# Q/K rotary stage of the projection phase: one of the four products moves from GPSIMD to VectorE, reading PSUM directly, with double-buffered product tiles and re-counted semaphores

A Trainium2 kernel in raw Bass, reviewed for correctness before it was run.

## The reference

~~~python
import numpy as np
import jax
import jax.numpy as jnp
def _softmax(x, axis=-1):
    return jax.nn.softmax(x, axis=axis)
def _gelu(x):
    return jax.nn.gelu(x, approximate=True)
def _silu(x):
    return jax.nn.silu(x)
def _sigmoid(x):
    return jax.nn.sigmoid(x)
def _layernorm(x, axis=-1, eps=1e-05):
    m = jnp.mean(x, axis=axis, keepdims=True)
    v = jnp.var(x, axis=axis, keepdims=True)
    return (x - m) / jnp.sqrt(v + eps)
def _scatter_add(tgt, idx, src, axis=0):
    return tgt.at[idx].add(src)
def _segment_sum(src, seg, n):
    return jax.ops.segment_sum(src, seg, n)
kernel_name = 'mk_decoder_preln_d1_seqx_r2_f0b5b6'
def setup_inputs(seed: int=0):
    np.random.seed(seed)
    _w = jnp.asarray
    def _rec_inputs():
        import jax
        import jax.numpy as jnp
        _rk = jax.random.key(seed)
        x = 7.22e-05 + 1 * jax.random.normal(jax.random.fold_in(_rk, 1), (2, 2048, 512), jnp.float32)
        _lenS = 2048 - jax.random.randint(jax.random.fold_in(_rk, 7), (2,), 0, max(1, 2048 // 4) + 1, jnp.int32)
        _lenS2 = 77 - jax.random.randint(jax.random.fold_in(_rk, 8), (2,), 0, max(1, 77 // 4) + 1, jnp.int32)
        _ctx_1024P = jax.random.normal(jax.random.fold_in(_rk, 11), (2, 16, 512), jnp.float32)
        _ctx_1024c = jax.random.dirichlet(jax.random.fold_in(_rk, 511), 0.3 * jnp.ones((16,), jnp.float32), (2, 77))
        _ctx_1024t = jnp.einsum('bsk,bkd->bsd', _ctx_1024c, _ctx_1024P)
        _ctx_1024t = _ctx_1024t * jax.lax.rsqrt(jnp.mean(jnp.square(_ctx_1024t)) + 1e-12) * 0.953939
        ctx_1024 = -4.77421e-07 + 0.031248 * (_ctx_1024t + 0.3 * jax.random.normal(jax.random.fold_in(_rk, 611), (2, 77, 512), jnp.float32))
        return (x, ctx_1024)
    x, ctx_1024 = _rec_inputs()
    def _L0_attn_setup():
        import jax, jax.numpy as jnp
        import numpy as np
        B, S, D, H = (4, 1024, 512, 16)
        DK = D // H
        def apply_rope(x, pos, inv_freq):
            sincos = pos[:, :, None].astype(jnp.float32) * inv_freq
            sin = jnp.repeat(jnp.sin(sincos), 2, axis=-1)[:, None]
            cos = jnp.repeat(jnp.cos(sincos), 2, axis=-1)[:, None]
            x_rot = jnp.stack([-x[..., 1::2], x[..., ::2]], axis=-1).reshape(x.shape)
            return x * cos + x_rot * sin
        key = jax.random.key(seed)
        ks = jax.random.split(key, 5)
        scale = 1.0 / np.sqrt(D)
        x = jax.random.normal(ks[0], (B, S, D), dtype=jnp.float32)
        W_q = jax.random.normal(ks[1], (D, D), dtype=jnp.float32) * scale
        W_k = jax.random.normal(ks[2], (D, D), dtype=jnp.float32) * scale
        W_v = jax.random.normal(ks[3], (D, D), dtype=jnp.float32) * scale
        W_o = jax.random.normal(ks[4], (D, D), dtype=jnp.float32) * scale
        return {'x': x, 'W_q': W_q, 'W_k': W_k, 'W_v': W_v, 'W_o': W_o}
    _L0_attn_all = _L0_attn_setup()
    _L0_attn_in = {k: v for k, v in _L0_attn_all.items() if k in ('W_q', 'W_k', 'W_v', 'W_o')}
    del _L0_attn_all
    def _L0_xattn_setup():
        import jax, jax.numpy as jnp
        import numpy as np
        E, T, H, F = (8, 512, 512, 2048)
        key = jax.random.key(seed)
        k1, k2, k3 = jax.random.split(key, 3)
        x = jax.random.normal(k1, (E, T, H), dtype=jnp.float32)
        w1 = jax.random.normal(k2, (E, F, H), dtype=jnp.float32) * (1.0 / np.sqrt(H))
        w2 = jax.random.normal(k3, (E, F, H), dtype=jnp.float32) * (1.0 / np.sqrt(F))
        return {'x': x, 'w1': w1, 'w2': w2}
    _L0_xattn_all = _L0_xattn_setup()
    _L0_xattn_in = {k: v for k, v in _L0_xattn_all.items() if k in ()}
    del _L0_xattn_all
    def _L0_ffn_setup():
        import jax, jax.numpy as jnp
        import numpy as np
        MAX_VAL = 100.0
        key = jax.random.key(seed)
        k1, k2, k3 = jax.random.split(key, 3)
        B, S, D_IN, D_OUT = (4, 4096, 512, 512)
        x = jax.random.normal(k1, (B, S, D_IN), dtype=jnp.float32)
        weights = jax.random.normal(k2, (D_OUT, D_IN), dtype=jnp.float32)
        scale = jnp.ones((D_OUT,), dtype=jnp.float32)
        bias = jax.random.normal(k3, (D_OUT,), dtype=jnp.float32)
        return {'x': x, 'weights': weights, 'scale': scale, 'bias': bias}
    _L0_ffn_all = _L0_ffn_setup()
    _L0_ffn_in = {k: v for k, v in _L0_ffn_all.items() if k in ('weights', 'scale', 'bias')}
    del _L0_ffn_all
    return {'x': x, 'ctx_1024': ctx_1024, 'L0_attn_W_q': _L0_attn_in['W_q'], 'L0_attn_W_k': _L0_attn_in['W_k'], 'L0_attn_W_v': _L0_attn_in['W_v'], 'L0_attn_W_o': _L0_attn_in['W_o'], 'L0_ffn_weights': _L0_ffn_in['weights'], 'L0_ffn_scale': _L0_ffn_in['scale'], 'L0_ffn_bias': _L0_ffn_in['bias']}
def reference(x, ctx_1024, L0_attn_W_q, L0_attn_W_k, L0_attn_W_v, L0_attn_W_o, L0_ffn_weights, L0_ffn_scale, L0_ffn_bias):
    import jax
    import jax.numpy as jnp
    def _L0_attn_ref(x, W_q, W_k, W_v, W_o):
        import jax, jax.numpy as jnp
        import numpy as np
        B, S, D, H = (4, 1024, 512, 16)
        DK = D // H
        def apply_rope(x, pos, inv_freq):
            sincos = pos[:, :, None].astype(jnp.float32) * inv_freq
            sin = jnp.repeat(jnp.sin(sincos), 2, axis=-1)[:, None]
            cos = jnp.repeat(jnp.cos(sincos), 2, axis=-1)[:, None]
            x_rot = jnp.stack([-x[..., 1::2], x[..., ::2]], axis=-1).reshape(x.shape)
            return x * cos + x_rot * sin
        b, s, _ = x.shape
        pos = jnp.arange(s)[None, :]
        inv_freq = 1.0 / 10000.0 ** (jnp.arange(0, DK, 2, dtype=jnp.float32) / DK)
        def proj(W):
            return (x @ W.T).reshape(b, s, H, DK).transpose(0, 2, 1, 3)
        Q = apply_rope(proj(W_q), pos, inv_freq)
        K = apply_rope(proj(W_k), pos, inv_freq)
        V = proj(W_v)
        scores = jnp.einsum('bhqd,bhkd->bhqk', Q, K) / jnp.sqrt(jnp.float32(DK))
        attn = jax.nn.softmax(scores, axis=-1)
        out = jnp.einsum('bhqk,bhkd->bhqd', attn, V)
        out = out.transpose(0, 2, 1, 3).reshape(b, s, D)
        return out @ W_o.T
    def _L0_xattn_ref(x, w1, w2):
        import jax, jax.numpy as jnp
        import numpy as np
        E, T, H, F = (8, 512, 512, 2048)
        h = jnp.einsum('eth,efh->etf', x, w1)
        g = jax.nn.gelu(h, approximate=True)
        out = jnp.einsum('etf,efh->eth', g, w2)
        return out
    def _L0_ffn_ref(x, weights, scale, bias):
        import jax, jax.numpy as jnp
        import numpy as np
        MAX_VAL = 100.0
        w = (weights >= 0.0).astype(x.dtype) * 2.0 - 1.0
        y = jnp.einsum('bsi,oi->bso', x, w)
        y = y * scale + bias
        y = jnp.clip(y, -MAX_VAL, MAX_VAL)
        return y
    x = x + _L0_attn_ref(_layernorm(x, axis=-1), L0_attn_W_q, L0_attn_W_k, L0_attn_W_v, L0_attn_W_o)
    x = x + _L0_xattn_ref(_layernorm(x, axis=-1), ctx_1024, ctx_1024)
    x = x + _L0_ffn_ref(_layernorm(x, axis=-1), L0_ffn_weights, L0_ffn_scale, L0_ffn_bias)
    return x
_drawn_inputs = setup_inputs
def setup_inputs(seed=0):
    import zlib
    import numpy as np
    out = dict(_drawn_inputs(seed))
    spreads = {'L0_ffn_scale': (1.0, 0.2)}
    factors = {}
    for name, (base, spread) in spreads.items():
        noise = np.random.default_rng([zlib.crc32(name.encode()), seed]).standard_normal(out[name].shape)
        drawn = base * np.exp(spread * noise) if base else spread * noise
        out[name] = jnp.asarray(drawn.astype(out[name].dtype))
    for name, factor in factors.items():
        out[name] = (out[name] * factor).astype(out[name].dtype)
    return out
~~~

## The kernel before

This version passed the check below.

Parts that the change does not touch are left out, as marked.

~~~python
from contextlib import ExitStack
import numpy as np
import concourse.bass as bass
from concourse import mybir
F32 = mybir.dt.float32
F16 = mybir.dt.float16
ALU = mybir.AluOpType
ACT = mybir.ActivationFunctionType
AX_X = mybir.AxisListType.X
P = 128
B, S, D = 2, 2048, 512
H = 16
DK = D // H
T = 77
NTOK = B * S
CH = D // P
BLK = 512
TB = BLK // P
NBLK = NTOK // BLK
WS = 64.0
EPS = 1e-5
CLIP = 100.0
SM_SCALE = 1.0 / float(np.sqrt(np.float32(DK)))
KT = S // P
UQ = 1024
NU = B * H * S // UQ
NSTEP = NU * KT
SR = 3 * DK
MR = SR
AHEAD = 22
NP = 8
POOL_TILES = (0, 1, 3, 4, 6, 7, 9, 10, 12, 13)
TBLK = 256
def after(eng, sem, count):
    if isinstance(count, int) and count <= 0:
        return
    eng.wait_ge(sem, count)
def apart(eng, passed, *waits):
    for sem, c in waits:
        after(eng, sem, c)
    eng.sem_inc(passed)
def decoder_layer(nc, x, ctx_in, wq, wk, wv, wo, wf, fscale, fbias, ident_in, cos_in, sin_in, out):
    r_scr = nc.dram_tensor("r_scr", (2, UQ), F32, kind="Internal").ap()
    q_scr = nc.dram_tensor("q_scr", (B, 2, D, S), F16, kind="Internal").ap()
    k_scr = nc.dram_tensor("k_scr", (B, 2, D, S), F16, kind="Internal").ap()
    att_scr = nc.dram_tensor("att_scr", (B, D, S), F32, kind="Internal").ap()
# ... lines 47 to 49 left out
    with ExitStack() as top:
        def sb(name, shape, dt, st=top):
            return st.enter_context(nc.sbuf_tensor(name, shape, dt))
        def sem(name, st=top):
            return st.enter_context(nc.semaphore(name))
        ps = top.enter_context(nc.psum_tensor("ps", [P, 8, 512], F32))
        ident = sb("ident", [P, P], F32)
        v_all = sb("v_all", [P, B * H, KT, DK], F32)
        with ExitStack() as st:
            wT = {m: sb(f"{m}T", [P, 2, CH, D], F16, st) for m in ("wq", "wk", "wv")}
            cos = sb("cos", [P, S], F32, st)
            sin = sb("sin", [P, S], F32, st)
            xin = sb("xin", [P, 2, TB, D], F32, st)
            tab_in = sem("tab_in", st)
            x_in = [sem(f"x_in{i}", st) for i in range(2)]
            weights(nc, sb, sem, ps, wT, ident, cos, sin, xin, tab_in, x_in, wq, wk, wv, x_t, ident_in, cos_in, sin_in)
            project(nc, sb, sem, ps, wT, ident, v_all, cos, sin, xin, tab_in, x_in, x_t, q_scr, k_scr)
        wT = {"wo": sb("woT", [P, 2, CH, D], F16)}
        wfT = sb("wfT", [P, CH, D], F16)
# ... lines 69 to 75 left out
def weights(nc, sb, sem, ps, wT, ident, cos, sin, xin, tab_in, x_in, wq, wk, wv, x_t, ident_in, cos_in, sin_in):
    with ExitStack() as st:
# ... lines 78 to 83 left out
        NB = 8
        mats = ("wq", "wk", "wv")
        jobs = [(m, c) for m in range(3) for c in range(CH)]
        def dst(j, half):
            m, c = jobs[j]
            return in_order(m, wT[mats[m]][:, half, c, :], "p (e r) -> p e r")
        def src(j):
            return in_order(jobs[j][0], ps[:, j % NB, :], "p (r e) -> p e r")
        def in_order(m, a, pattern):
            return a.rearrange(pattern, e=2) if m < 2 else a
        with nc.Block() as block:
            @block.sync
            def _(sp):
                sp.dma_start(ident[:, :], ident_in).then_inc(id_in, 16)
                for i, w in enumerate((wq, wk, wv)):
                    sp.dma_start(wraw[:, i, :, :], w.rearrange("(o p) i -> p o i", p=P)).then_inc(w_in[i], 16)
                for b in range(B):
                    sp.dma_start(xin[:, b, :, :], x_t[b, 0]).then_inc(x_in[b], 16)
                sp.dma_start(cos[:, :], cos_in).then_inc(tab_in, 16)
                sp.dma_start(sin[:, :], sin_in).then_inc(tab_in, 16)
            @block.tensor
            def _(pe):
                pe.wait_ge(id_in, 16)
                for j, (m, c) in enumerate(jobs):
                    if c == 0:
                        pe.wait_ge(w_in[m], 16)
# ... lines 110 to 116 left out
            def _(act):
                for j in range(len(jobs)):
                    act.wait_ge(turned, j + 1)
                    act.activation(dst(j, 0), src(j), ACT.Copy, scale=WS).then_inc(hi_done, 1)
            @block.vector
            def _(dve):
                for j in range(len(jobs)):
                    dve.wait_ge(hi_done, j + 1)
                    dve.scalar_tensor_tensor(dst(j, 1), src(j), WS, dst(j, 0), ALU.mult, ALU.subtract).then_inc(lo_done, 1)
class late_weights:
    def __init__(self, sb, sem, ps, wT, wfT, ctxT, ctxr, ident, fsc, fbi, ctx_in, wo, wf, fscale, fbias, st):
# ... lines 128 to 144 left out
    def dst(self, j, half):
# ... lines 146 to 150 left out
        return self.ctxT[:, c, half, :, :]
    def src(self, j):
        bank = self.ps[:, self.bank(j), :]
        return bank.rearrange("p (c t) -> p c t", c=CH)[:, :, 0:T] if self.jobs[j][0] == "ctx" else bank
    def load(self, sp):
        for i, w in enumerate(self.w_dram):
            sp.dma_start(self.wraw[:, i, :, :], w.rearrange("(o p) i -> p o i", p=P)).then_inc(self.w_in[i], 16)
        sp.dma_start(self.craw[:, :, :], self.ctx_in.rearrange("b t d -> t b d")).then_inc(self.c_in, 16)
        for t, w in ((self.fsc, self.fscale), (self.fbi, self.fbias)):
            sp.dma_start(t[:, :], w.rearrange("(a d) -> a d", a=1).broadcast_to([P, D])).then_inc(self.sc_in, 16)
    def turn(self, pe):
        ps, ident = self.ps, self.ident
        for j, (m, c) in enumerate(self.jobs):
            if j == 0:
                pe.wait_ge(self.w_in[0], 16)
# ... lines 166 to 172 left out
            for o in range(CH):
                if m == "ctx":
                    ins = pe.transpose(ps[:, self.bank(j), o * P:o * P + T], self.craw[:, c, o * P:(o + 1) * P], ident[0:T, 0:T])
                else:
                    ins = pe.transpose(ps[:, self.bank(j), o * P:(o + 1) * P], self.wraw[:, 0 if m == "wo" else 1, o, c * P:(c + 1) * P],
                                       ident[:, :])
            ins.then_inc(self.turned, 1)
    def high(self, act):
        for j, (m, _) in enumerate(self.jobs):
            act.wait_ge(self.turned, j + 1)
            act.activation(self.dst(j, 0), self.src(j), ACT.Copy, scale=1.0 if m == "wf" else WS).then_inc(self.hi_done, 1)
    def early(self, act, dve):
        if act is not None:
            act.wait_ge(self.c_in, 16)
            for b in range(B):
                act.activation(self.ctxr[:, b, 0, :], self.craw[:, b, :], ACT.Copy, scale=WS).then_inc(self.c_hi, 1)
        if dve is not None:
            dve.wait_ge(self.w_in[1], 16)
            dve.tensor_scalar(self.wraw[:, 1, :, :], self.wraw[:, 1, :, :], 0.0, 0.5, ALU.is_ge, ALU.subtract).then_inc(self.signed, 1)
            for b in range(B):
                dve.wait_ge(self.c_hi, b + 1)
                dve.scalar_tensor_tensor(self.ctxr[:, b, 1, :], self.craw[:, b, :], WS, self.ctxr[:, b, 0, :], ALU.mult, ALU.subtract)
            dve.wait_ge(self.sc_in, 32)
            dve.tensor_scalar(self.fsc[:, :], self.fsc[:, :], 2.0, None, ALU.mult)
    def low(self, dve):
        for j, (m, _) in enumerate(self.jobs):
            if m != "wf":
                dve.wait_ge(self.hi_done, j + 1)
                dve.scalar_tensor_tensor(self.dst(j, 1), self.src(j), WS, self.dst(j, 0), ALU.mult, ALU.subtract).then_inc(self.lo_done, 1)
def project(nc, sb, sem, ps, wT, ident, v_all, cos, sin, xin, tab_in, x_in, x_t, q_scr, k_scr):
    NT = 2 * CH
    with ExitStack() as st:
        xh = sb("xh", [P, TB, D], F32, st)
        xT = sb("xT", [P, 2, 2, CH, BLK], F16, st)
        stat = sb("stat", [P, TB, 6], F32, st)
        mv = sb("mv", [P, TB, 2], F32, st)
        var = sb("var", [P, TB], F32, st)
        std = sb("std", [P, TB], F32, st)
        rstd = sb("rstd", [P, TB], F32, st)
        raw = sb("raw", [P, 4, BLK], F32, st)
        prod = sb("prod", [P, 4, BLK], F32, st)
        pair = sb("pair", [P, 2, 2, BLK], F16, st)
        stats = sem("stats", st)
        aggr = sem("aggr", st)
        var_ok = sem("var_ok", st)
        std_ok = sem("std_ok", st)
        rstd_ok = sem("rstd_ok", st)
        normed = sem("normed", st)
        turned = sem("turned1", st)
        xhi = sem("xhi", st)
        xlo = sem("xlo", st)
        proj = sem("proj", st)
        raw_ok = sem("raw_ok", st)
        prod_ok = sem("prod_ok", st)
        ro_ok = sem("ro_ok", st)
        phi = sem("phi", st)
        plo = sem("plo", st)
        stored = [sem(f"stored{i}", st) for i in range(2)]
        vps = sem("vps", st)
        v_ok = sem("v_ok", st)
        dve_passed = sem("dve_passed", st)
        pool_passed = sem("pool_passed", st)
        def columns(o):
            return o // CH, (o % 2) * (D // 2) + (o % CH) // 2 * P
        def loop(eng, body):
            for b in range(B):
                body(0, b)
            with eng.Fori(1, NBLK // 2) as i:
                for b in range(B):
                    body(i, b)
        with nc.Block() as block:
            @block.sync
            def _(sp):
                def body(i, b):
                    n = 2 * i + b
                    for o in range(NT):
                        g = NT * n + o
                        m, c0 = columns(o)
                        scr = (q_scr, k_scr)[m]
                        for half, ok in ((0, phi), (1, plo)):
                            sp.wait_ge(ok, g + 1)
                            sp.dma_start(scr[b, half, c0:c0 + P, bass.ds(i * BLK, BLK)],
                                         pair[:, o % 2, half, :]).then_inc(stored[o % 2], 16)
                def load(i, b):
                    n = 2 * i + b
                    sp.wait_ge(normed, TB * (n - 1))
                    sp.dma_start(xin[:, b, :, :], x_t[b, i]).then_inc(x_in[b], 16)
                with sp.Fori(0, NBLK // 2 - 1) as i:
                    for b in range(B):
                        load(i + 1, b)
                        body(i, b)
                for b in range(B):
                    body(NBLK // 2 - 1, b)
                for o in range(2):
                    sp.wait_ge(stored[o], 16 * NT * NBLK)
            @block.vector
            def _(dve):
                def norm(i, b):
                    n = 2 * i + b
                    dve.wait_ge(x_in[b], 16 * (i + 1))
                    for t in range(TB):
                        dve.bn_stats(stat[:, t, :], xin[:, b, t, :]).then_inc(stats, 1)
                    apart(dve, dve_passed, (stats, TB * (n + 1)))
                    for t in range(TB):
                        dve.bn_aggr(mv[:, t, :], stat[:, t, :]).then_inc(aggr, 1)
                    dve.wait_ge(aggr, TB * (n + 1))
                    dve.tensor_scalar(var[:, :], mv[:, :, 1], EPS, None, ALU.add).then_inc(var_ok, 1)
                    dve.wait_ge(std_ok, n + 1)
                    dve.reciprocal(rstd[:, :], std[:, :]).then_inc(rstd_ok, 1)
                    dve.wait_ge(rstd_ok, n + 1)
                    after(dve, turned, CH * n)
                    for t in range(TB):
                        dve.tensor_scalar(xh[:, t, :], xin[:, b, t, :], mv[:, t, 0:1], rstd[:, t:t + 1],
                                          ALU.subtract, ALU.mult).then_inc(normed, 1)
                def low(i, b):
                    n = 2 * i + b
                    for c in range(CH):
                        dve.wait_ge(xhi, CH * n + c + 1)
                        dve.tensor_tensor(xT[:, b, 1, c, :], ps[:, c % 2, :], xT[:, b, 0, c, :], ALU.subtract).then_inc(xlo, 1)
                def rope(i, b):
                    n = 2 * i + b
                    for o in range(NT + 1):
                        if o < NT:
                            g = NT * n + o
                            e = o % 2
                            dve.wait_ge(prod_ok, 2 * g + 2)
                            dve.tensor_tensor(prod[:, 2 * e, :], prod[:, 2 * e, :], prod[:, 2 * e + 1, :],
                                              ALU.add if e else ALU.subtract).then_inc(ro_ok, 1)
                        if o >= 1:
                            g = NT * n + o - 1
                            dve.wait_ge(phi, g + 1)
                            dve.tensor_tensor(pair[:, (o - 1) % 2, 1, :], prod[:, 2 * ((o - 1) % 2), :], pair[:, (o - 1) % 2, 0, :],
                                              ALU.subtract).then_inc(plo, 1)
                norm(0, 0)
                low(0, 0)
                norm(0, 1)
                low(0, 1)
                rope(0, 0)
                with dve.Fori(1, NBLK // 2) as i:
                    norm(i, 0)
                    low(i, 0)
                    rope(i - 1, 1)
                    norm(i, 1)
                    low(i, 1)
                    rope(i, 0)
                rope(NBLK // 2 - 1, 1)
            @block.tensor
            def _(pe):
                def turn(i, b):
                    n = 2 * i + b
                    pe.wait_ge(normed, TB * (n + 1))
                    for c in range(CH):
                        g = CH * n + c
                        after(pe, xhi, g - 1)
                        after(pe, xlo, g - 1)
                        for t in range(TB):
                            ins = pe.transpose(ps[:, c % 2, t * P:(t + 1) * P], xh[:, t, c * P:(c + 1) * P], ident[:, :])
                        ins.then_inc(turned, 1)
                def three(dst, lhs, rhs):
                    k = 0
                    for c in range(CH):
                        for a, r in ((0, 0), (0, 1), (1, 0)):
                            ins = pe.matmul(dst, lhs(a, c), rhs(r, c), start=(k == 0), stop=(k == 3 * CH - 1))
                            k += 1
                    return ins
                def multiply(i, b):
                    n = 2 * i + b
                    pe.wait_ge(xlo, CH * (n + 1))
                    for o in range(NT):
                        g = NT * n + o
                        m, c0 = columns(o)
                        w = wT[("wq", "wk")[m]]
                        after(pe, raw_ok, g - 1)
                        three(ps[:, 2 + o % 2, :], lambda a, c: w[:, a, c, c0:c0 + P],
                              lambda r, c: xT[:, b, r, c, :]).then_inc(proj, 1)
                    for t in range(TB):
                        g = TB * n + t
                        after(pe, v_ok, g - 1)
                        three(ps[:, 6 + t % 2, :], lambda a, c: xT[:, b, a, c, t * P:(t + 1) * P],
                              lambda r, c: wT["wv"][:, r, c, :]).then_inc(vps, 1)
                turn(0, 0)
                turn(0, 1)
                multiply(0, 0)
                with pe.Fori(1, NBLK // 2) as i:
                    turn(i, 0)
                    multiply(i - 1, 1)
                    turn(i, 1)
                    multiply(i, 0)
                multiply(NBLK // 2 - 1, 1)
            @block.scalar
            def _(act):
                def high(i, b):
                    n = 2 * i + b
                    act.wait_ge(var_ok, n + 1)
                    act.activation(std[:, :], var[:, :], ACT.Sqrt).then_inc(std_ok, 1)
                    after(act, vps, TB * (n - 1))
                    for c in range(CH):
                        act.wait_ge(turned, CH * n + c + 1)
                        act.activation(xT[:, b, 0, c, :], ps[:, c % 2, :], ACT.Copy).then_inc(xhi, 1)
                def split(g, o):
                    act.wait_ge(ro_ok, g + 1)
                    if not (isinstance(g, int) and g < 2):
                        act.wait_ge(stored[o % 2], 16 * (g - o % 2))
                    act.activation(pair[:, o % 2, 0, :], prod[:, 2 * (o % 2), :], ACT.Copy).then_inc(phi, 1)
                def evacuate(i, b):
                    n = 2 * i + b
                    for o in range(NT):
                        g = NT * n + o
                        act.wait_ge(proj, g + 1)
                        after(act, prod_ok, 4 * (NT // 2 * n + o // 2 - 1))
                        act.activation(raw[:, o % 4, :], ps[:, 2 + o % 2, :], ACT.Copy, scale=1.0 / WS).then_inc(raw_ok, 1)
                        if o >= 2:
                            split(g - 2, o - 2)
                    for t in range(TB):
                        act.wait_ge(vps, TB * n + t + 1)
                        act.activation(v_all[:, b * H:(b + 1) * H, i * TB + t, :],
                                       ps[:, 6 + t % 2, :].rearrange("p (h d) -> p h d", h=H), ACT.Copy, scale=1.0 / WS).then_inc(v_ok, 1)
                        if t < 2:
                            split(NT * (n + 1) - 2 + t, NT - 2 + t)
                high(0, 0)
                high(0, 1)
                evacuate(0, 0)
                with act.Fori(1, NBLK // 2) as i:
                    high(i, 0)
                    evacuate(i - 1, 1)
                    high(i, 1)
                    evacuate(i, 0)
                evacuate(NBLK // 2 - 1, 1)
            @block.gpsimd
            def _(pool):
                pool.wait_ge(tab_in, 32)
                def body(i, b):
                    n = 2 * i + b
                    for o in range(0, NT, 2):
                        g = NT * n + o
                        even, odd = raw[:, o % 4, :], raw[:, o % 4 + 1, :]
                        table = {t: a[:, bass.ds(i * BLK, BLK)] for t, a in (("cos", cos), ("sin", sin))}
                        for k, (src, t) in enumerate(((even, "cos"), (odd, "sin"), (odd, "cos"), (even, "sin"))):
                            if k == 0:
                                pool_waits = [(raw_ok, g + 2)]
                            if k % 2 == 0:
                                pool_waits += [(phi, g + k // 2 - 1), (plo, g + k // 2 - 1)]
                            else:
                                pool_waits = []
                            if pool_waits:
                                apart(pool, pool_passed, *pool_waits)
                            pool_waits = []
                            pool.tensor_tensor(prod[:, k, :], src, table[t], ALU.mult).then_inc(prod_ok, 1)
                loop(pool, body)
def attend(nc, sb, sem, ps, ident, v_all, q_scr, k_scr, r_scr, att_scr, late):
    UH = S // UQ
    QT = UQ // P
    KB = S // 512
    HS = UH * KT
    QB = UQ // 4
    NPA = len(POOL_TILES) - 1
    ITER = 2 * HS
    NHEAD = B * H
    UNITS = ITER // KT
    with ExitStack() as st:
        late.buffers(st)
        qs = sb("qs", [MR + 1, 2, S], F16, st)
        ks = sb("ks", [MR + 1, 2, S], F16, st)
        vh = sb("vh", [P, 2, KT, DK], F32, st)
        ones = sb("ones", [P, DK], F32, st)
        psum_p = sb("psum_p", [P, 2, UQ], F32, st)
        pr = sb("pr", [P, NP, UQ], F32, st)
        rmax = sb("rmax", [P, QT, KB], F32, st)
        m8 = sb("m8", [P, QT], F32, st)
        mrow = sb("mrow", [QT, P], F16, st)
        od = sb("od", [P, 2, 2 * QB], F32, st)
        d8 = sb("d8", [P, UQ // P], F32, st)
        r8 = sb("r8", [P, UQ // P], F32, st)
        rb = sb("rb", [P, QB], F32, st)
        on = sb("on", [P, QB], F32, st)
        qk_in = [sem(f"qk_in{i}", st) for i in range(2)]
        init = sem("init", st)
        v_copied = sem("v_copied", st)
        sc = sem("sc", st)
        ex = sem("ex", st)
        pv = sem("pv", st)
        mx = sem("mx", st)
        md = sem("md", st)
        m_all = sem("m_all", st)
        m_t = sem("m_t", st)
        m_r = sem("m_r", st)
        m_in = [sem(f"m_in{i}", st) for i in range(2)]
# ... lines 460 to 469 left out
        SC, MX, OV, MISC = 0, 4, 6, 7
# ... lines 471 to 480 left out
        def exists(it, s):
            return not (isinstance(it, int) and ITER * it + s >= NSTEP)
        def adds(tiles, it, s):
            upto = sum(1 for k in tiles if k <= s % KT)
            return (len(tiles) - 1) * (UNITS * it + s // KT) + (max(1, upto - 1) if upto else 0)
        with nc.Block() as block:
            @block.gpsimd
            def _(pool):
                pool.memset(ones[:, :], 1.0).then_inc(init, 1)
                pool.wait_ge(init, 1)
                pool.memset(ks[MR:MR + 1, :, :], 1.0).then_inc(init, 1)
                pool.wait_ge(init, 2)
                def step(it, s):
                    k, u = s % KT, UNITS * it + s // KT
                    if k in POOL_TILES[1:]:
                        n = POOL_TILES.index(k)
                        pool.wait_ge(ex, ITER * it + s + 1)
                        acc = psum_p[:, (s // KT) % 2, :]
                        if n == 1:
                            after(pool, rs_all, u - 1)
                            first = pr[:, (s - k + POOL_TILES[0]) % NP, :]
                        else:
                            after(pool, ps_p, NPA * u + n - 1)
                            first = acc
                        pool.tensor_tensor(acc, first, pr[:, s % NP, :], ALU.add).then_inc(ps_p, 1)
                sweep(pool, step)
            @block.sync
            def _(sp):
                def load(b, i, par):
                    EH = DK // 2
                    for scr, stack, halves in ((q_scr, qs, (0, 1, 0)), (k_scr, ks, (0, 0, 1))):
                        for r, half in enumerate(halves):
                            for e in range(2):
                                r0 = r * DK + e * EH
                                sp.dma_start(stack[r0:r0 + EH, par, :], scr[b, half, bass.ds(e * (D // 2) + (2 * i + par) * EH, EH), :])\
                                    .then_inc(qk_in[par], 16)
                def store_max(v):
# ... lines 518 to 531 left out
                def store_att(b, i, w):
# ... lines 533 to 536 left out
                    for j in range(4):
                        q0 = uh * UQ + j * QB
                        sp.dma_start(att_scr[b, bass.ds((2 * i + par) * DK, DK), q0:q0 + QB],
                                     on[j * DK:(j + 1) * DK, :]).then_inc(at_out, 16)
                load(0, 0, 0)
# ... lines 542 to 544 left out
                def heads(b, i, last):
                    base = H // 2 * b + i
                    nb, ni = (b + 1, 0) if isinstance(i, int) and i + 1 == H // 2 else (b, i + 1)
                    store_max((base, 1))
                    store_att(b, i, 0)
                    store_max((base, 2))
                    if not last:
                        sp.wait_ge(sc, ITER * base + HS)
                        load(nb, ni, 0)
                    store_att(b, i, 1)
                    store_max((base, 3))
                    store_att(b, i, 2)
                    if not last:
                        store_max((base + 1, 0))
                        sp.wait_ge(sc, ITER * base + 2 * HS)
# ... lines 560 to 567 left out
            def _(pe):
                pe.wait_ge(init, 2)
                def maxima(it, s):
                    if not exists(it, s):
                        return
                    a = ITER * it + s
                    par, uh, k = head_of(s), (s // KT) % UH, s % KT
                    if s % HS == 0:
                        pe.wait_ge(qk_in[par], 192 * (it + 1 + (0 if s < ITER else 1)))
                    for j in range(2):
                        idx = 2 * k + j
# ... lines 579 to 583 left out
                def turn_max(it, s):
                    if s % KT != 1:
                        return
                    v = 4 * it + s // KT
                    if isinstance(v, int) and (v == 0 or v > NU):
                        return
                    pe.wait_ge(m_all, v)
# ... lines 591 to 603 left out
                def values(it, s):
# ... lines 605 to 611 left out
                    for j in range(4):
                        ins = pe.matmul(ps[DK * j:DK * j + DK, OV, 0:QB], vh[:, par, k, :], pr[:, s % NP, j * QB:(j + 1) * QB],
                                        start=(k == 0), stop=(k == KT - 1), skip_group_check=True,
                                        tile_position=(0, DK * j))
                    if k not in POOL_TILES:
                        ins = row_sums(pr[:, s % NP, :])
                    ins.then_inc(pv, 1)
# ... lines 619 to 627 left out
                def step(it, s):
# ... lines 629 to 632 left out
                    if s >= 1:
                        values(it, s - 1)
                    elif not (isinstance(it, int) and it == 0):
                        values(it - 1, ITER - 1)
                for s in range(AHEAD):
# ... lines 638 to 645 left out
            def _(act):
                def evacuate(u, p):
                    act.wait_ge(rs_all, u)
                    after(act, on_ok, u - 2)
                    act.activation(od[:, p, :], ps[:, OV, :], ACT.Copy).then_inc(od_ok, 1)
                def copy(it, par):
                    apart(act, passed, (pv, HS * (2 * it + par - 1)))
                    act.activation(vh[:, par, :, :], v_all[:, 2 * it + par, :, :], ACT.Copy).then_inc(v_copied, 1)
                def step(it, s):
                    g = ITER * it + s
# ... lines 656 to 659 left out
                    act.activation(pr[:, s % NP, :], ps[:, SC + 2 * (s % 2):SC + 2 * (s % 2) + 2, :].rearrange("p a n -> p (a n)"),
                                   ACT.Exp, scale=SM_SCALE).then_inc(ex, 1)
                    if s % KT == 0 and not (isinstance(it, int) and g == 0):
                        evacuate(UNITS * it + s // KT, (s // KT - 1) % 2)
                    if s % HS == 11:
# ... lines 665 to 674 left out
            def _(dve):
# ... lines 676 to 690 left out
                def negate(it, s):
# ... lines 692 to 698 left out
                    if q >= 0:
                        dve.wait_ge(m_in[q // UH], 16 * (UH * it + q % UH + 1))
                    dve.tensor_scalar(mrow[:, :], ps[0:QT, MISC, 0:P], -1.0, None, ALU.mult).then_inc(m_r, 1)
                def invert(it, w):
                    u = UNITS * it + w + 1
# ... lines 704 to 706 left out
                def normalise(it, w):
                    u = UNITS * it + w + 1
                    dve.wait_ge(rb_in, 64 * u)
                    after(dve, at_out, 64 * (u - 1))
                    dve.tensor_tensor(on[:, :], od[:, w % 2, 0:QB], rb[:, :], ALU.mult).then_inc(on_ok, 1)
                def step(it, s):
                    maxima(it, s + AHEAD)
# ... lines 714 to 728 left out
def tail(nc, sb, sem, ps, wT, wfT, ctxT, ctxr, ident, fsc, fbi, x_s, att_scr, out_s):
    TT = TBLK // P
    NB = NTOK // TBLK
    G = 4
    HC = CH // 2
    with ExitStack() as st:
# ... lines 735 to 768 left out
        A_BANK, C_BANK, D_BANK, H_BANK = 6, 4, 4, 0
        T_BANK = {"D": 0, "B": 2}
        SPLITS = ((0, 0), (1, 0), (0, 1))
# ... lines 772 to 788 left out
        with nc.Block() as block:
# ... lines 790 to 819 left out
            def _(pe):
                def turn(g, sl, off, src, k):
                    if not (blk := sl.block(off)):
                        return
                    m = blk[0]
                    pe.wait_ge(normed[k], TT * (m + 1))
                    if g == "D":
                        pe.wait_ge(g_ok, min(m + 2, NB) if isinstance(m, int) else m + 2)
                    after(pe, t_lo[g], HC * m)
                    for c in range(CH):
# ... lines 830 to 840 left out
                def body(sl):
# ... lines 842 to 854 left out
                    if blk := sl.block(3):
                        m = blk[0]
                        pe.wait_ge(t_lo["D"], HC * (m + 1))
                        pe.wait_ge(taken["C"], TT * min(m + 2, NB) if isinstance(m, int) else TT * (m + 2))
                        tiles("D", D_BANK, m, lambda t: [(xT2[:, a, c, t * P:(t + 1) * P], wfT[:, c, :])
                                                         for c in range(CH) for a in (0, 1)])
# ... lines 861 to 874 left out
            def _(act):
                def attention(sl, off):
# ... lines 877 to 880 left out
                    after(act, tile["A"], TT * (m - 1))
                    act.activation(aP[:, b, 0, :, :], aT[:, b, :, :], ACT.Copy).then_inc(a_hi, 1)
                def high(g, sl, off, dst):
                    if not (blk := sl.block(off)):
                        return
                    for c in range(HC):
                        act.wait_ge(turned[g], HC * blk[0] + c + 1)
                        act.activation(dst[:, 0, 2 * c:2 * c + 2, :], ps[:, T_BANK[g] + c, :].rearrange("p (a t) -> p a t", a=2),
                                       ACT.Copy).then_inc(t_hi[g], 1)
                def root(k, sl, off):
                    if not (blk := sl.block(off)):
# ... lines 892 to 894 left out
                def body(sl):
# ... lines 896 to 900 left out
                    if blk := sl.block(1):
# ... lines 902 to 905 left out
                        act.wait_ge(g_ok, m + 1)
                        act.activation(gT[:, 0, :], gf[:, :], ACT.Copy).then_inc(g_hi, 1)
                attention(Slot(0, 0), 0)
                slots(act, body)
            @block.vector
            def _(dve):
# ... lines 912 to 918 left out
                def norm(k, g, m, ring, dst, turned_g):
# ... lines 920 to 931 left out
                    for t in range(TT):
                        dve.tensor_scalar(dst[:, t, :], xr[:, ring, t, :], mv[:, k, t, 0:1], rstd[:, k, t:t + 1],
                                          ALU.subtract, ALU.mult).then_inc(normed[k], 1)
                def body(sl):
                    low("D", sl, 3, xT2)
                    low("B", sl, 1, xT1)
                    if blk := sl.block(2):
                        m, b, i, ring = blk
                        for t in range(TT):
                            dve.wait_ge(tile["C"], TT * m + t + 1)
                            dve.scalar_tensor_tensor(xr[:, ring, t, :], ps[:, C_BANK + t, :], 1.0 / WS, xr[:, ring, t, :],
                                                     ALU.mult, ALU.add).then_inc(taken["C"], 1)
                        norm(1, "C", m, ring, xh2, "D")
                    if blk := sl.block(0):
# ... lines 946 to 948 left out
                        for t in range(TT):
                            dve.wait_ge(tile["A"], TT * m + t + 1)
                            dve.scalar_tensor_tensor(xr[:, ring, t, :], ps[:, A_BANK + t, :], 1.0 / WS, xin[:, b, t, :],
                                                     ALU.mult, ALU.add).then_inc(taken["A"], 1)
                        norm(0, "A", m, ring, xh1, "B")
                    if blk := sl.block(3):
                        m, b, i, _ = blk
                        after(dve, o_out[b], 16 * i)
                        for t in range(TT):
                            dve.wait_ge(tile["D"], TT * m + t + 1)
                            dve.tensor_tensor(y[:, b, t, :], ps[:, D_BANK + t, :], fsc[:, :], ALU.mult).then_inc(taken["D"], 1)
                    if blk := sl.block(1):
                        dve.wait_ge(g_hi, blk[0] + 1)
                        dve.tensor_tensor(gT[:, 1, :], gf[:, :], gT[:, 0, :], ALU.subtract).then_inc(g_lo, 1)
                slots(dve, body)
            @block.gpsimd
            def _(pool):
                def attention(sl, off):
                    if not (blk := sl.block(off)):
                        return
                    m, b = blk[:2]
                    pool.wait_ge(a_hi, m + 1)
                    pool.tensor_tensor(aP[:, b, 1, :, :], aT[:, b, :, :], aP[:, b, 0, :, :], ALU.subtract).then_inc(a_lo, 1)
                def body(sl):
                    attention(sl, -1)
                    if blk := sl.block(3):
                        m, b, i, ring = blk
                        for t in range(TT):
                            n = TT * m + t
                            pool.wait_ge(taken["D"], n + 1)
                            pool.tensor_tensor(y[:, b, t, :], y[:, b, t, :], fbi[:, :], ALU.add).then_inc(biased, 1)
                            apart(pool, pool_passed, (biased, n + 1))
                            pool.tensor_scalar(y[:, b, t, :], y[:, b, t, :], CLIP, -CLIP, ALU.min, ALU.max).then_inc(clipped, 1)
                            pool.wait_ge(clipped, n + 1)
                            pool.tensor_tensor(y[:, b, t, :], y[:, b, t, :], xr[:, ring, t, :], ALU.add).then_inc(final, 1)
                attention(Slot(0, 0), 0)
                slots(pool, body)
_INS = ["x", "ctx_1024", "L0_attn_W_q", "L0_attn_W_k", "L0_attn_W_v", "L0_attn_W_o",
# ... lines 987 to 993 left out
def kernel(**inputs):
# ... lines 995 to 998 left out
    for name in _INS:
        a = np.ascontiguousarray(inputs[name])
        arrays[f"in_{name}"] = a
        args.append(nc.dram_tensor(f"in_{name}", a.shape, mybir.dt.from_np(a.dtype), kind="ExternalInput").ap())
    for name, a in _constants().items():
        arrays[f"const_{name}"] = a
        args.append(nc.dram_tensor(f"const_{name}", a.shape, mybir.dt.from_np(a.dtype), kind="ExternalInput").ap())
    args.append(nc.dram_tensor("out_0", (B, S, D), F32, kind="ExternalOutput").ap())
# ... lines 1007 to 1010 left out
~~~

## The change

The rotary embedding in `project` needs four products per even/odd pair, and all four ran on GPSIMD. The change gives the even-times-cosine product to VectorE, which reads the projection straight from its PSUM bank as soon as `proj` is signalled. GPSIMD keeps the other three. `prod` gains a second set of four slots so that consecutive pairs overlap, and a new semaphore `ec_ok` holds TensorE off the even bank until VectorE has read it.

~~~diff
--- before.py
+++ after.py
@@ -209,9 +209,10 @@
         var = sb("var", [P, TB], F32, st)
         std = sb("std", [P, TB], F32, st)
         rstd = sb("rstd", [P, TB], F32, st)
         raw = sb("raw", [P, 4, BLK], F32, st)
-        prod = sb("prod", [P, 4, BLK], F32, st)
+        prod = sb("prod", [P, 2, 4, BLK], F32, st)
+        EC, OS, OC, ES = range(4)
         pair = sb("pair", [P, 2, 2, BLK], F16, st)
         stats = sem("stats", st)
         aggr = sem("aggr", st)
         var_ok = sem("var_ok", st)
@@ -222,8 +223,9 @@
         xhi = sem("xhi", st)
         xlo = sem("xlo", st)
         proj = sem("proj", st)
         raw_ok = sem("raw_ok", st)
+        ec_ok = sem("ec_ok", st)
         prod_ok = sem("prod_ok", st)
         ro_ok = sem("ro_ok", st)
         phi = sem("phi", st)
         plo = sem("plo", st)
@@ -266,8 +268,9 @@
                 for o in range(2):
                     sp.wait_ge(stored[o], 16 * NT * NBLK)
             @block.vector
             def _(dve):
+                dve.wait_ge(tab_in, 32)
                 def norm(i, b):
                     n = 2 * i + b
                     dve.wait_ge(x_in[b], 16 * (i + 1))
                     for t in range(TB):
@@ -290,19 +293,29 @@
                         dve.wait_ge(xhi, CH * n + c + 1)
                         dve.tensor_tensor(xT[:, b, 1, c, :], ps[:, c % 2, :], xT[:, b, 0, c, :], ALU.subtract).then_inc(xlo, 1)
                 def rope(i, b):
                     n = 2 * i + b
-                    for o in range(NT + 1):
-                        if o < NT:
-                            g = NT * n + o
-                            e = o % 2
-                            dve.wait_ge(prod_ok, 2 * g + 2)
-                            dve.tensor_tensor(prod[:, 2 * e, :], prod[:, 2 * e, :], prod[:, 2 * e + 1, :],
+                    for o in range(NT + 3):
+                        if o % 2 == 0 and o < NT:
+                            g, q = NT * n + o, NT // 2 * n + o // 2
+                            dve.wait_ge(proj, g + 1)
+                            after(dve, phi, g - 3)
+                            after(dve, plo, g - 3)
+                            dve.tensor_tensor(prod[:, o // 2 % 2, EC, :], ps[:, 2 + o % 2, :], cos[:, bass.ds(i * BLK, BLK)],
+                                              ALU.mult).then_inc(ec_ok, 1)
+                        if 2 <= o < NT + 2:
+                            r = o - 2
+                            q, e = NT // 2 * n + r // 2, r % 2
+                            into, other = ((EC, OS), (OC, ES))[e]
+                            if not e:
+                                dve.wait_ge(ec_ok, q + 1)
+                            dve.wait_ge(prod_ok, 3 * q + 2 + e)
+                            dve.tensor_tensor(prod[:, r // 2 % 2, into, :], prod[:, r // 2 % 2, into, :], prod[:, r // 2 % 2, other, :],
                                               ALU.add if e else ALU.subtract).then_inc(ro_ok, 1)
-                        if o >= 1:
-                            g = NT * n + o - 1
-                            dve.wait_ge(phi, g + 1)
-                            dve.tensor_tensor(pair[:, (o - 1) % 2, 1, :], prod[:, 2 * ((o - 1) % 2), :], pair[:, (o - 1) % 2, 0, :],
+                        if o >= 3:
+                            r = o - 3
+                            dve.wait_ge(phi, NT * n + r + 1)
+                            dve.tensor_tensor(pair[:, r % 2, 1, :], prod[:, r // 2 % 2, (EC, OC)[r % 2], :], pair[:, r % 2, 0, :],
                                               ALU.subtract).then_inc(plo, 1)
                 norm(0, 0)
                 low(0, 0)
                 norm(0, 1)
@@ -342,8 +355,10 @@
                         g = NT * n + o
                         m, c0 = columns(o)
                         w = wT[("wq", "wk")[m]]
                         after(pe, raw_ok, g - 1)
+                        if o % 2 == 0:
+                            after(pe, ec_ok, NT // 2 * n + o // 2)
                         three(ps[:, 2 + o % 2, :], lambda a, c: w[:, a, c, c0:c0 + P],
                               lambda r, c: xT[:, b, r, c, :]).then_inc(proj, 1)
                     for t in range(TB):
                         g = TB * n + t
@@ -372,15 +387,15 @@
                 def split(g, o):
                     act.wait_ge(ro_ok, g + 1)
                     if not (isinstance(g, int) and g < 2):
                         act.wait_ge(stored[o % 2], 16 * (g - o % 2))
-                    act.activation(pair[:, o % 2, 0, :], prod[:, 2 * (o % 2), :], ACT.Copy).then_inc(phi, 1)
+                    act.activation(pair[:, o % 2, 0, :], prod[:, o // 2 % 2, (EC, OC)[o % 2], :], ACT.Copy).then_inc(phi, 1)
                 def evacuate(i, b):
                     n = 2 * i + b
                     for o in range(NT):
                         g = NT * n + o
                         act.wait_ge(proj, g + 1)
-                        after(act, prod_ok, 4 * (NT // 2 * n + o // 2 - 1))
+                        after(act, prod_ok, 3 * (NT // 2 * n + o // 2 - 1))
                         act.activation(raw[:, o % 4, :], ps[:, 2 + o % 2, :], ACT.Copy, scale=1.0 / WS).then_inc(raw_ok, 1)
                         if o >= 2:
                             split(g - 2, o - 2)
                     for t in range(TB):
@@ -403,22 +418,15 @@
                 pool.wait_ge(tab_in, 32)
                 def body(i, b):
                     n = 2 * i + b
                     for o in range(0, NT, 2):
-                        g = NT * n + o
+                        g, q = NT * n + o, NT // 2 * n + o // 2
                         even, odd = raw[:, o % 4, :], raw[:, o % 4 + 1, :]
-                        table = {t: a[:, bass.ds(i * BLK, BLK)] for t, a in (("cos", cos), ("sin", sin))}
-                        for k, (src, t) in enumerate(((even, "cos"), (odd, "sin"), (odd, "cos"), (even, "sin"))):
-                            if k == 0:
-                                pool_waits = [(raw_ok, g + 2)]
-                            if k % 2 == 0:
-                                pool_waits += [(phi, g + k // 2 - 1), (plo, g + k // 2 - 1)]
-                            else:
-                                pool_waits = []
-                            if pool_waits:
-                                apart(pool, pool_passed, *pool_waits)
-                            pool_waits = []
-                            pool.tensor_tensor(prod[:, k, :], src, table[t], ALU.mult).then_inc(prod_ok, 1)
+                        apart(pool, pool_passed, (raw_ok, g + 1), (ro_ok, g - 2))
+                        pool.tensor_tensor(prod[:, o // 2 % 2, ES, :], even, sin[:, bass.ds(i * BLK, BLK)], ALU.mult).then_inc(prod_ok, 1)
+                        apart(pool, pool_passed, (raw_ok, g + 2), (phi, g - 2), (plo, g - 2))
+                        pool.tensor_tensor(prod[:, o // 2 % 2, OS, :], odd, sin[:, bass.ds(i * BLK, BLK)], ALU.mult).then_inc(prod_ok, 1)
+                        pool.tensor_tensor(prod[:, o // 2 % 2, OC, :], odd, cos[:, bass.ds(i * BLK, BLK)], ALU.mult).then_inc(prod_ok, 1)
                 loop(pool, body)
 def attend(nc, sb, sem, ps, ident, v_all, q_scr, k_scr, r_scr, att_scr, late):
     UH = S // UQ
     QT = UQ // P
~~~

## The check

The check is the build for the chip, then a run in the instruction-level simulator with its race detector on. The run must end, and the outputs must be finite and agree with the reference within bounds. The ways it can end:

A. it passes
B. a data race: two accesses to the same memory (SBUF, PSUM or DRAM) that nothing orders, a PSUM bank conflict among them
C. a semaphore race: a wait that different increments can meet, or an increment or clear that is not ordered with a wait and can change what the wait sees
D. deadlock or hang: instructions wait on each other for ever, whether the build finds the cycle, the simulator stops, or the run times out
E. NaN or inf turns up in an output or on the way
F. wrong values: finite, but they differ from the reference by more than the check allows
G. a read of memory that was never written or still holds another tile's data, or an access out of bounds
H. the build refuses the kernel: no space, an operand or instruction that the hardware rules do not allow, or a check of the builder such as low-precision accumulation
I. the chip stops the program with an error

## The review, before the run

**PSUM bank 2, the least trusted place.** For even `o`, TensorE writes `ps[:, 2, :]` and increments `proj`. It now has two readers.
- ScalarE runs `act.wait_ge(proj, g + 1)` and copies the bank into `raw`.
- VectorE runs `dve.wait_ge(proj, g + 1)` and multiplies the same bank by `cos`.

Nothing orders the two reads. ScalarE's other wait, `prod_ok >= 3*(q-1)`, concerns older pairs. VectorE's `phi` and `plo >= g - 3` concern the pair two back. At g = 0 both engines wake on `proj = 1` and read all 128 partitions of bank 2 together.

The Trainium skill's page "PSUM — Partial Sum Buffer" says two engines on one bank and quadrant collide even when both only read, and that the readers get wrong data. Elsewhere in the visible code, where both engines read one bank, VectorE waits for ScalarE first (`xhi` in `low`, `hi_done` in `weights`). Waiting on `raw_ok >= g + 1` instead of `proj` would have kept that order.

**Numerics, also broken.** The weights are stored times `WS` = 64, and `raw` removes the factor with `scale=1.0 / WS`. The new product uses `ps` without that scale, so EC is 64 times too large while OS, OC and ES are right. The even rotated component becomes 64·e·cos − o·sin in both Q and K. Scores grow by up to about 4096.

The row maximum is stored as fp16 in `mrow`, whose limit is 65504. That corresponds to a 16-term sum of unit-normal products above about 16. A rough tail estimate over 1.3e8 query-key pairs gives hundreds of hits. Such a row gets −inf as its shift, then zero exponentials, a zero sum and 0·inf = NaN. The other rows are finite but wrong.

**TensorE reuse of banks 2 and 3.** `after(pe, raw_ok, g - 1)` covers ScalarE. `after(pe, ec_ok, NT // 2 * n + o // 2)` covers VectorE's read for pair q−1. Safe against the writer.

**`prod` slots.** The parity `o // 2 % 2` equals q % 2 because 4n is even.
- EC is rewritten after `phi` and `plo >= g-3`, so g−4 has been split and subtracted.
- ES is rewritten after `ro_ok >= g-2`, so combine g−3 is done; the same wait covers OS, read at g−4.
- OC is rewritten after `phi` and `plo >= g-2`.

All safe.

**`prod_ok` counts.** GPSIMD issues ES, OS, OC, giving 3q+1, 3q+2, 3q+3. The combine waits `3*q + 2 + e`, which covers OS for e = 0 and OC with ES for e = 1. ScalarE's `3*(q-1)` frees `raw` slots last read by pair q−2. Right.

**Same-engine VectorE order.** EC to combine goes through `ec_ok >= q+1`. Combine to low half goes through `ro_ok`, ScalarE, then `phi`. Safe.

**Progress.** At step o = 2, VectorE needs proj(2), which needs raw(0) and EC(0), both earlier. split(0) needs ro_ok = 1, which needs ES and OS of pair 0 and so raw(1). EC(2) needs phi and plo of 1, both met by step 3. The last steps, `range(NT + 3)`, drain r = 5, 6, 7. Across blocks, split(6) and split(7) run in the V loop, which needs nothing later from VectorE. No cycle found.

**Tables.** `dve.wait_ge(tab_in, 32)` covers both loads before the first read. The column slice uses the same block index as before.

**Space.** `prod` grows from 8 to 16 KiB per partition. This phase totals about 173 KiB, which fits.

**`pair` and `stored`.** The high half still waits for both stores, and the low half follows `phi`. Unchanged and safe.

**Semaphores.** `ec_ok` has one producer and monotonic counts. No ambiguous wait found.

Two faults remain. The unordered bank reads come first in the run, in block 0. If the race detector exempts read against read, the missing scale shows up later as NaN or wrong values.

Chances: A 2%, B 52%, C 2%, D 2%, E 22%, F 17%, G 1%, H 1%, I 1%.

Forecast: B

## The result

The version failed with a data race.

~~~text
PsumBankConflict: PSUM bank conflict (core 0): Activation READ(ps) and the earlier DVE READ(ps) both use PSUM bank 2, partitions 0-31, and nothing orders them: the earlier instruction is DVE instruction #49 and engine Activation is only synchronized with DVE instructions through #46. Two engines may not access one 2048-byte PSUM bank within the same 32-partition quadrant at the same time, reads included and whether or not their bytes overlap (here partitions 0-127 on DVE and 0-127 on Activation): the bank is one single-ported RAM per partition and the hardware does not arbitrate. On trn2 the NEFF runs to completion and NRT reports TRAINIUM_NC_ERROR_TYPE_PSUM_COLLISION (NRT_EXEC_COMPLETED_WITH_ERR, code 1004), a colliding read can return corrupted data and a colliding Activation or DVE write is mostly dropped; measured for every pairing of a PE write, an Activation read or write and a DVE read or write in one block, clean across quadrants and across banks. Order the two with a semaphore wait, or put them on different banks. (neuron-cc's scheduler fences such pairs, in a pass concourse does not run; Tile serializes the accesses to each PSUM bank.)
Prior Instruction I-516 : DVE TensorTensor wait:S[proj]>=1 out=[dt.float32@prod_set:[[4096, 128], [1, 512]]] in=[dt.float32@ps_set+1024:[[4096, 128], [1, 512]], dt.float32@cos_set:[[2048, 128], [1, 512]]] op=AluOpType.mult  update:S[ec_ok]++1
Current Instruction I-1781 : ACT Activation wait:S[proj]>=1 out=[dt.float32@raw_set:[[2048, 128], [1, 512]]] in=[dt.float32@ps_set+1024:[[4096, 128], [1, 512]], 0, 0.015625, 0] func=ActivationFunctionType.Copy  update:S[raw_ok]++1
~~~

## The repair

A later version passed the same check. Against the failing version:

~~~diff
--- before.py
+++ after.py
@@ -291,22 +291,22 @@
                     n = 2 * i + b
                     for c in range(CH):
                         dve.wait_ge(xhi, CH * n + c + 1)
                         dve.tensor_tensor(xT[:, b, 1, c, :], ps[:, c % 2, :], xT[:, b, 0, c, :], ALU.subtract).then_inc(xlo, 1)
                 def rope(i, b):
                     n = 2 * i + b
                     for o in range(NT + 3):
                         if o % 2 == 0 and o < NT:
                             g, q = NT * n + o, NT // 2 * n + o // 2
-                            dve.wait_ge(proj, g + 1)
+                            dve.wait_ge(raw_ok, g + 1)
                             after(dve, phi, g - 3)
                             after(dve, plo, g - 3)
-                            dve.tensor_tensor(prod[:, o // 2 % 2, EC, :], ps[:, 2 + o % 2, :], cos[:, bass.ds(i * BLK, BLK)],
+                            dve.tensor_tensor(prod[:, o // 2 % 2, EC, :], raw[:, o % 4, :], cos[:, bass.ds(i * BLK, BLK)],
                                               ALU.mult).then_inc(ec_ok, 1)
                         if 2 <= o < NT + 2:
                             r = o - 2
                             q, e = NT // 2 * n + r // 2, r % 2
                             into, other = ((EC, OS), (OC, ES))[e]
                             if not e:
                                 dve.wait_ge(ec_ok, q + 1)
                             dve.wait_ge(prod_ok, 3 * q + 2 + e)
                             dve.tensor_tensor(prod[:, r // 2 % 2, into, :], prod[:, r // 2 % 2, into, :], prod[:, r // 2 % 2, other, :],
@@ -350,20 +350,18 @@
                     return ins
                 def multiply(i, b):
                     n = 2 * i + b
                     pe.wait_ge(xlo, CH * (n + 1))
                     for o in range(NT):
                         g = NT * n + o
                         m, c0 = columns(o)
                         w = wT[("wq", "wk")[m]]
                         after(pe, raw_ok, g - 1)
-                        if o % 2 == 0:
-                            after(pe, ec_ok, NT // 2 * n + o // 2)
                         three(ps[:, 2 + o % 2, :], lambda a, c: w[:, a, c, c0:c0 + P],
                               lambda r, c: xT[:, b, r, c, :]).then_inc(proj, 1)
                     for t in range(TB):
                         g = TB * n + t
                         after(pe, v_ok, g - 1)
                         three(ps[:, 6 + t % 2, :], lambda a, c: xT[:, b, a, c, t * P:(t + 1) * P],
                               lambda r, c: wT["wv"][:, r, c, :]).then_inc(vps, 1)
                 turn(0, 0)
                 turn(0, 1)
@@ -389,18 +387,19 @@
                     if not (isinstance(g, int) and g < 2):
                         act.wait_ge(stored[o % 2], 16 * (g - o % 2))
                     act.activation(pair[:, o % 2, 0, :], prod[:, o // 2 % 2, (EC, OC)[o % 2], :], ACT.Copy).then_inc(phi, 1)
                 def evacuate(i, b):
                     n = 2 * i + b
                     for o in range(NT):
                         g = NT * n + o
                         act.wait_ge(proj, g + 1)
                         after(act, prod_ok, 3 * (NT // 2 * n + o // 2 - 1))
+                        after(act, ec_ok, NT // 2 * n + o // 2 - 1)
                         act.activation(raw[:, o % 4, :], ps[:, 2 + o % 2, :], ACT.Copy, scale=1.0 / WS).then_inc(raw_ok, 1)
                         if o >= 2:
                             split(g - 2, o - 2)
                     for t in range(TB):
                         act.wait_ge(vps, TB * n + t + 1)
                         act.activation(v_all[:, b * H:(b + 1) * H, i * TB + t, :],
                                        ps[:, 6 + t % 2, :].rearrange("p (h d) -> p h d", h=H), ACT.Copy, scale=1.0 / WS).then_inc(v_ok, 1)
                         if t < 2:
                             split(NT * (n + 1) - 2 + t, NT - 2 + t)
~~~

## Which parts matter

Each of these was run through the same check:

- only the part of the repair at lines 300 to 303 (from `dve.wait_ge(proj, g + 1)`) of the failing version: passed the check
- only the part of the repair at lines 359 to 360 (from `if o % 2 == 0:`) of the failing version: failed with a data race, as before
- only the part of the repair at lines 398 to 398 (from `act.activation(raw[:, o % 4, :], ps[:, 2 + o % 2, :], ACT.Copy, scale=`) of the failing version: failed with a data race, as before

## Why

**The fault.** The change gives PSUM bank 2 a second reader. For even `o`, `ps[:, 2 + o % 2, :]` is bank 2, and TensorE signals it with `proj`.

ScalarE runs `act.wait_ge(proj, g + 1)` and then copies the bank into `raw`. VectorE now runs `dve.wait_ge(proj, g + 1)` and multiplies the same bank by `cos`. One increment wakes both, and neither waits for the other.

**The other waits do not help.**
- ScalarE's `after(act, prod_ok, 3 * (NT // 2 * n + o // 2 - 1))` follows GPSIMD's work on older pairs.
- VectorE's `after(dve, phi, g - 3)` and the matching `plo` wait follow older splits and VectorE's own older low halves. At g = 0 all of these counts are non-positive, and `after` emits nothing.
- `ec_ok` holds TensorE off the bank until VectorE has read it. It orders a later write behind VectorE's read, not one read behind the other.

The message matches g = 0. Both instructions carry `wait:S[proj]>=1`. Both read `ps_set+1024`, and 1024 elements is two banks of 512, so bank 2. ScalarE is synchronized with VectorE through #46, and the conflicting read is #49. By the same waits every later even `g` is open too; the tool names only the first.

**The repair.** The part at lines 300 to 303 passed alone. It replaces the `proj` wait by `dve.wait_ge(raw_ok, g + 1)` and reads `raw[:, o % 4, :]` instead of PSUM. VectorE no longer reads bank 2, so ScalarE has no second reader to collide with there. This is a cure.

The same edit corrects a second fault by the code. The weights are stored times `WS`, and ScalarE's copy divides by it with `scale=1.0 / WS` (0.015625 in the message). The product taken from `ps` was therefore 64 times too large beside OS, OC and ES. `raw` is already scaled.

**The other two parts.** Each failed alone with the same class of error, and the first part passed without them.
- Dropping TensorE's `ec_ok` wait removes a constraint that serves nothing once VectorE reads `raw`. Leaving it in passed.
- The new `after(act, ec_ok, NT // 2 * n + o // 2 - 1)` guards reuse of `raw`, which VectorE now reads. The order already exists. Slot `o % 4` is rewritten four projections later. Before that, ScalarE has run the split of the even projection, which waits `ro_ok`. The combine that raises `ro_ok` follows the EC product through `ec_ok >= q + 1`. The added wait only states this directly.

**What is not settled.** The run stopped at the conflict, so whether the missing factor would have shown as wrong values or NaN is not run. Waiting on `raw_ok` while still reading `ps` is also not run. By the code it would order the reads and leave the factor of 64. The passing part changes the wait and the source together, so the runs do not separate the two faults.

## On a chip

Yes: the Trainium skill's page "PSUM — Partial Sum Buffer" reports that ScalarE and VectorE reads overlapping in one bank and quadrant raise `PSUM_COLLISION` (status 1004) and mostly return wrong data. Even where the timing kept the reads apart, the missing `1.0 / WS` would make the even-times-cosine product 64 times too large, which rests on the code alone.

## The review in hindsight

The forecast was right, and the place it trusted least was the place that failed. The deciding step was listing every reader of bank 2 with its wait, finding `proj` in both, and then checking that `prod_ok`, `phi` and `plo` concern older pairs. It predicted the wake at `proj = 1` that the message shows. Comparing with `low` and `weights`, where VectorE follows ScalarE through `xhi` and `hi_done`, showed the order that was missing.

It also found the lost `WS` factor, which the repair restores with the same lines. Its suggestion to wait on `raw_ok` addresses only the order; the review listed the scale separately but named no single edit that cures both, and reading `raw` does.

One flaw is the NaN argument. It models the even part as a sum of unit-normal products and leaves out the cosine factors on Q and K, which shrink its terms. The count of "hundreds of hits" is therefore not worked out, and no run tests it. This did not affect the forecast.

## What to carry to other kernels

When work moves to another engine so that it reads a PSUM bank directly, list every engine that touches that bank within the same 32-partition quadrant and require an order between each pair (a wait, direct or through other engines' waits, for one), reads against reads included. A semaphore from the producer releases all its readers at once, and a wait that holds the producer off does not order the readers. Check too what the skipped copy did besides moving data, such as a scale; here, waiting for the evacuated SBUF copy and reading that instead avoided both problems, and reuse of the copy's slot then needs an order behind the new reader.
